# A change to a kernel

A Trainium2 kernel in raw Bass. Each change is traced through the code before it is run; then its result is given, and at the end why.

## The inputs

From the reference program:

~~~python
kernel_name = 'mk_audio_tower_d4_tok_aud1d512_r4_2a2860'
~~~

The reference program's inputs, by name, type and shape:

~~~text
x: float32 [64, 4000]
L0_attn_in_proj_w: float32 [3, 512, 128]
L0_attn_conv_w: float32 [3, 256, 4]
L0_attn_conv_b: float32 [3, 256]
L0_attn_x_proj_w: float32 [3, 64, 256]
L0_attn_dt_proj_w: float32 [3, 256, 32]
L0_attn_dt_proj_b: float32 [3, 256]
L0_attn_A_log: float32 [3, 256, 16]
L0_attn_D_param: float32 [3, 256]
L0_attn_out_proj_w: float32 [3, 128, 256]
L0_attn_ln_g: float32 [3, 128]
L0_attn_ln_b: float32 [3, 128]
L0_attn_lstm_w_ih: float32 [2, 256, 128]
L0_attn_lstm_w_hh: float32 [2, 256, 64]
L0_attn_lstm_b_ih: float32 [2, 256]
L0_attn_lstm_b_hh: float32 [2, 256]
L0_attn_fusion_w: float32 [128, 256]
L0_attn_fusion_b: float32 [128]
L0_ffn_switch_w: float32 [16, 128]
L0_ffn_switch_b: float32 [16]
L0_ffn_expert_w: float32 [16, 128, 128]
L0_ffn_expert_b: float32 [16, 128]
L1_attn_w_qkv: float32 [128, 384]
L1_attn_b_qkv: float32 [384]
L1_attn_w_proj: float32 [128, 128]
L1_attn_b_proj: float32 [128]
L1_ffn_ln1_g: float32 [128]
L1_ffn_ln1_b: float32 [128]
L1_ffn_Wr: float32 [128, 64]
L1_ffn_codebook: float32 [64, 64]
L1_ffn_W1: float32 [64, 128, 512]
L1_ffn_b1: float32 [64, 512]
L1_ffn_W2: float32 [64, 512, 128]
L1_ffn_b2: float32 [64, 128]
L1_ffn_Ws1: float32 [128, 256]
L1_ffn_bs1: float32 [256]
L1_ffn_Ws2: float32 [256, 128]
L1_ffn_bs2: float32 [128]
L1_ffn_ffln_g: float32 [128]
L1_ffn_ffln_b: float32 [128]
L1_ffn_Wf1: float32 [128, 512]
L1_ffn_bf1: float32 [512]
L1_ffn_Wf2: float32 [512, 128]
L1_ffn_bf2: float32 [128]
L2_attn_L_param: float32 [128, 64]
L2_attn_P_left: float32 [128, 64, 2]
L2_attn_P_right: float32 [128, 2, 64]
L2_attn_B: float32 [128, 64]
L2_attn_C: float32 [128, 64]
L2_attn_D: float32 [128]
L2_attn_log_dt: float32 [128, 1]
L2_ffn_Ws: float32 [128, 8]
L2_ffn_bs: float32 [8]
L2_ffn_W1: float32 [8, 128, 512]
L2_ffn_b1: float32 [8, 512]
L2_ffn_W2: float32 [8, 512, 128]
L2_ffn_b2: float32 [8, 128]
L3_attn_Wq: float32 [128, 128]
L3_attn_Wk: float32 [128, 128]
L3_attn_Wv: float32 [128, 128]
L3_ffn_router_w: float32 [128, 8]
L3_ffn_router_b: float32 [8]
L3_ffn_Wi: float32 [8, 128, 512]
L3_ffn_Wh: float32 [8, 128, 512]
L3_ffn_b: float32 [8, 512]
L3_ffn_Wo: float32 [8, 128, 128]
L3_ffn_bo: float32 [8, 128]
~~~

## The kernel

This version passes the check below. Parts that the changes do not touch are left out, as marked.

~~~python
import concourse.bass as bass
from concourse import mybir
from contextlib import ExitStack, contextmanager
import numpy as np
F32 = mybir.dt.float32
BF16 = mybir.dt.bfloat16
F16 = mybir.dt.float16
I32 = mybir.dt.int32
U32 = mybir.dt.uint32
ALU = mybir.AluOpType
ACT = mybir.ActivationFunctionType
AX = mybir.AxisListType
NB = 64
S = 33
# ... lines 15 to 19 left out
BANK = 512
# ... lines 21 to 26 left out
        self.eng, self.sem, self.n, self.at = eng, sem, 0, None
# ... lines 28 to 38 left out
        self.at = None
# ... lines 40 to 51 left out
def sbuf(nc, ctx, name, shape, dt=F32):
    return ctx.enter_context(nc.sbuf_tensor(unique(nc, name), shape, dt))
def psum(nc, ctx, name, shape, dt=F32):
# ... lines 55 to 59 left out
def stage(nc, names):
    Retired.entered += 1
    number = Retired.entered
    held = ExitStack()
    sems = [held.enter_context(nc.semaphore(unique(nc, n))) for n in names.split()]
    yield sems
    for s in sems:
        nc.gpsimd.sem_clear(s)
    for last, old in [r for r in Retired.waiting if r[0] < number]:
        old.close()
    Retired.waiting = [r for r in Retired.waiting if r[0] >= number] + [(Retired.entered, held)]
# ... lines 71 to 78 left out
LNU = [424, 424, 424, 420, 420]
# ... lines 80 to 85 left out
def layernorm(nc, cst, src, dst, gain=None, shift=None, fetch=()):
    with ExitStack() as ctx:
# ... lines 88 to 91 left out
        rstd = sbuf(nc, ctx, "rstd", [128, n, LNU[0]], F32)
        (centered, copied, squared_act, squared_dve, var_ready, logged, rstd_ready, scaled, shifted, fetched) = ctx.enter_context(
            stage(nc, "centered copied squared_act squared_dve var_ready logged rstd_ready scaled shifted fetched"))
# ... lines 95 to 112 left out
        def _(pe):
            def center(c):
                nc.tensor.matmul(cen(c), cst["cen"], part(src, c), start=True, stop=True).then_inc(centered, 1)
            def var(c):
# ... lines 117 to 119 left out
                nc.tensor.matmul(var_ps[:, c % 3, 0:LNU[c]], cst["avg"], squares(c), start=True, stop=True).then_inc(var_ready, 1)
# ... lines 121 to 132 left out
        def _(act):
            def square(c):
                act.wait_ge(centered, c + 1)
                nc.scalar.activation(squares(c), cen(c), ACT.Square).then_inc(squared_act, 1)
            def root(c):
                act.wait_ge(var_ready, c + 1)
                r = rstd[:, c, 0:LNU[c]]
                nc.scalar.activation(r, var_ps[:, c % 3, 0:LNU[c]], ACT.Ln, bias=cst["eps"]).then_inc(logged, 1)
                act.wait_ge(logged, c + 1)
                nc.scalar.activation(r, r, ACT.Exp, scale=-0.5).then_inc(rstd_ready, 1)
# ... lines 143 to 150 left out
        def _(dve):
# ... lines 152 to 156 left out
            def scale(c):
                dve.wait_ge(rstd_ready, c + 1)
# ... lines 159 to 169 left out
def layernorm_twice(nc, cst, src, once, twice, gain, shift, cols, fetch):
    with ExitStack() as ctx:
# ... lines 172 to 175 left out
        rstd = sbuf(nc, ctx, "rstd", [128, n, 2, LNU[0]], F32)
# ... lines 177 to 199 left out
        def _(pe):
            def center(c):
                nc.tensor.matmul(cen(c), cst["cen"], part(src, c), start=True, stop=True).then_inc(centered, 1)
            def var(c):
# ... lines 204 to 206 left out
                nc.tensor.matmul(var_ps[:, c % 3, 0:LNU[c]], cst["avg"], squares(c), start=True, stop=True).then_inc(var_ready, 1)
# ... lines 208 to 219 left out
        def _(act):
            def square(c):
                act.wait_ge(centered, c + 1)
                nc.scalar.activation(squares(c), cen(c), ACT.Square).then_inc(squared_act, 1)
            def root(c):
                act.wait_ge(var_ready, c + 1)
                v, r = var_ps[:, c % 3, 0:LNU[c]], rstd[:, c, :, 0:LNU[c]]
                nc.scalar.activation(r[:, 0, :], v, ACT.Ln, bias=cst["eps"]).then_inc(logged, 1)
                nc.scalar.activation(r[:, 1, :], v, ACT.Ln, scale=1.0 + EPS, bias=eps2[:, :]).then_inc(logged_twice, 1)
                act.wait_ge(logged, c + 1)
                act.wait_ge(logged_twice, c + 1)
                nc.scalar.activation(r, r, ACT.Exp, scale=-0.5).then_inc(rstd_ready, 1)
# ... lines 232 to 243 left out
        def _(dve):
# ... lines 245 to 249 left out
            def scale(c):
                dve.wait_ge(rstd_ready, c + 1)
# ... lines 252 to 314 left out
SQ = 13
SEQS = [13, 13, 13, 13, 12]
NSC = len(SEQS)
SCW = SQ * S
NI = NL * NSC
# ... lines 320 to 323 left out
KAPPA = 2.0 ** -26
# ... lines 325 to 327 left out
PER_ITEM = 3
LSTM_ITEMS = S // PER_ITEM
def item(j):
    l, c = j // NSC, j % NSC
    return l, c * SCW, SEQS[c] * S
def by_seq(ap):
    return ap.rearrange("p (b s) -> p b s", s=S)
def mamba_lstm(nc, cst, w_dram, cw_dram, lstm_dram, xn, m, hT, norm):
    with ExitStack() as ctx:
        def sb(name, shape, dt=F32):
            return sbuf(nc, ctx, name, shape, dt)
# ... lines 339 to 346 left out
        edge = sb("edge", [128, 5])
        u = sb("u", [128, 2, 2, SCW])
        sz = sb("sz", [128, 3, 2, SCW])
        dt = sb("dt", [128, 2, 2, SCW])
        du = sb("du", [128, 2, 2, SCW])
        xd = sb("xd", [DTR + 2 * DST + 1, 2, SCW])
        mag = sb("mag", [128, 2, SCW])
        e = sb("e", [128, 2, SCW])
        low = sb("low", [128, 2, SCW])
        pos = sb("pos", [128, 2, SCW])
# ... lines 357 to 363 stand in the diff
        dBu = sb("dBu", [128, 2, 2 * SCW])
        hst = sb("hst", [128, HR, 2 * SCW])
        wih = sb("wih", [128, 4, 2, H2])
        whh = sb("whh", [128, 4, 2, H2])
        lb = sb("lb", [128, 3, 4])
        fw = sb("fw", [128, 2, D])
        fb = sb("fb", [128, 1])
# ... lines 371 to 375 left out
        bc_rows = nc.dram_tensor(unique(nc, "bc_rows"), [3, 2 * DST, SCW], F32, kind="Internal").ap()
        dA = psum(nc, ctx, "dA", [128, 2, 2 * BANK], F32)
        py = psum(nc, ctx, "py", [128, 2, BANK], F32)
        side = psum(nc, ctx, "side", [128, BANK], F32)
        gate_ps = psum(nc, ctx, "gate_ps", [128, BANK], F32)
        pre = gate_ps[:, 0:4 * NB].rearrange("p (g b) -> p g b", b=NB)
        act3 = gate_ps[:, 4 * NB:7 * NB].rearrange("p (g b) -> p g b", b=NB)
        (w_loaded, cw_loaded, l_loaded, l_zeroed, ones_set, edge_set, built_first, built, chain, x_ready, u_raw, z_ready, z_raw, u_gated,
         z_gated, xd_ready, xd_done, rows_stored) = ctx.enter_context(
            stage(nc, "w_loaded cw_loaded l_loaded l_zeroed ones_set edge_set built_first built act_chain x_ready u_raw z_ready z_raw u_gated "
                      "z_gated xd_ready xd_done rows_stored"))
        (d_ready, mag_ready, d_read, e_ready, capped, w_ready, sq_w_ready, ln_ready, low_logged, low_ready, high_ready, dt_done, du_done) = ctx.enter_context(
# ... lines 388 to 395 stand in the diff
        c_loaded = ctx.enter_context(stage(nc, " ".join(f"c_loaded{k}" for k in range(NBS))))
        block = ctx.enter_context(nc.Block())
        def W(l, name, a=0, n=None):
            at, width = MW[name]
            return w[:, l, at + a:at + (width if n is None else a + n)]
        def source(j):
            l, at, n = item(j)
# ... lines 403 to 405 left out
        def bank(j, what):
            if j == 0 and what in ("d0", "d1"):
                return py[:, int(what[1]), :]
            if j < 2 and what in ("x1", "z0"):
                return py[:, 0 if what == "x1" else 1, :]
            return gate_ps[:, :] if j < 2 and what == "z1" else side[:, :]
        @block.sync
        def _(sp):
# ... lines 414 to 420 left out
            def store(j):
                l, at, n = item(j)
                sp.wait_ge(xd_done, j + 1)
# ... lines 424 to 436 left out
            for j in range(NI):
                l, at, n = item(j)
                for k in range(NGR):
# ... lines 440 to 448 left out
                    if k == (1 if j else 2) and j + 1 < NI:
# ... lines 450 to 453 left out
        def _(pe):
            def mm(out, weight, moving, **kw):
                return nc.tensor.matmul(out, weight, moving, **kw)
            def project(j, k):
                l, at, n = item(j)
                if k == 3 or k == 5:
                    h = (k - 3) // 2
                    if h == 0:
                        if l >= 1:
                            pe.wait_ge(w_loaded, 16 * (NL - 1))
                        if l >= 1:
                            pe.wait_ge(built, DCV * l)
                        elif j >= 1:
                            pe.wait_ge(built_first, DCV)
                        if l >= 1:
# ... lines 469 to 476 stand in the diff
                        pe.wait_ge(u_raw, 2 * j - 3)
                    for r in range(DCV):
                        if j == 0 and h == 0:
                            pe.wait_ge(built_first, r + 1)
                        o = by_seq(bank(j, f"x{h}")[:, 0:n])[:, :, r:S]
                        last = mm(o, wt[:, l % 2, DCV - 1 - r, h * 128:h * 128 + 128], by_seq(source(j))[:, :, 0:S - r],
                                  start=(r == 0), stop=(r == DCV - 1), skip_group_check=True)
                    last.then_inc(x_ready, 1)
                if k == 7 or k == 8:
                    h = k - 7
                    if j == 1:
                        if h == 0:
                            pe.wait_ge(d_read, 2)
                        else:
                            pe.wait_ge(z_gated, 1)
                    elif j >= 2:
# ... lines 493 to 496 left out
                    mm(bank(j, f"z{h}")[:, 0:n], W(l, "wi", DIN + h * 128, 128), source(j), start=True,
                       stop=True).then_inc(z_ready, 1)
                if k == 11:
                    if j >= 2:
                        pe.wait_ge(z_gated, j + 1)
                    pe.wait_ge(u_gated, j + 1)
                    for h in range(2):
                        last = mm(side[0:64, 0:n], W(l, "xp", h * 64, 64), u[:, j % 2, h, 0:n], start=(h == 0), stop=(h == 1))
                    last.then_inc(xd_ready, 1)
            def delta(j, h):
                l, at, n = item(j)
# ... lines 508 to 517 stand in the diff
                    pe.wait_ge(d_read, 2 * j + 1)
                mm(bank(j, f"d{h}")[:, 0:n], W(l, "dw", h * 128, 128)[0:DTR + 2 * DST + 1, :], xd[:, j % 2, 0:n],
                   start=True, stop=True).then_inc(d_ready, 1)
            def back(j, k):
# ... lines 522 to 530 stand in the diff
                    for h in range(2):
                        last = mm(side[:, 0:n], wop[:, l, h, :], yz[:, h, 0:n], start=False, stop=(h == 1))
                    last.then_inc(cent_ready, 1)
                if k == 15:
                    pe.wait_ge(sq_ready, j + 1)
                    pe.wait_ge(cent_kept, j + 1)
                    mm(side[:, 0:n], cst["avg"], sq[:, 0:n], start=True, stop=True).then_inc(var_ready, 1)
# ... lines 538 to 544 stand in the diff
                    l, h = p // 2, p % 2
                    last = mm(side[:, (p % 4) * 128:(p % 4) * 128 + 128], W(l, "wo", h * 128, 128), cen[:, :],
                              start=True, stop=True, skip_group_check=True)
                last.then_inc(wop_ready, 1)
            xs = xn[:, :].rearrange("p (b s) -> p s b", s=S)
            def lstm(t):
                if t == 0:
# ... lines 552 to 565 left out
            def fuse(c):
# ... lines 567 to 569 left out
                if c == NSC - 1:
                    pe.wait_ge(y_gated, NI)
# ... lines 572 to 575 left out
                pe.wait_ge(m_done, LAST + c + 1)
                mm(o, fw[:, 0, :], m[:, at:at + n], start=False, stop=True).then_inc(fused, 1)
            def add(g):
                j, k = g // DST, g % DST
                l, at, n = item(j)
# ... lines 581 to 594 left out
                project(0, k)
            delta(0, 0)
            delta(0, 1)
            for k in (3, 5, 7, 8, 11):
                project(1, k)
            lstm(0)
            for g in range(NI * DST):
# ... lines 602 to 619 stand in the diff
                    lstm(PER_ITEM * (j + 1))
            add(NI * DST - 1)
            back(NI - 1, 12)
            back(NI - 1, 15)
            fuse(NSC - 2)
            fuse(NSC - 1)
        @block.scalar
        def _(act):
            a = nc.scalar.activation
            link = Chain(act, chain)
            def opened(j):
                l, at, n = item(j)
                for h in range(2):
                    act.wait_ge(x_ready, 2 * j + h + 1)
                    last = a(u[:, j, h, 0:n], bank(j, f"x{h}")[:, 0:n], ACT.Silu, bias=W(l, "cb", h, 1))
                last.then_inc(u_gated, 1)
                for h in range(2):
                    act.wait_ge(z_ready, 2 * j + h + 1)
                    last = a(sz[:, j, h, 0:n], bank(j, f"z{h}")[:, 0:n], ACT.Silu)
                last.then_inc(z_gated, 1)
            def project(j, k):
                l, at, n = item(j)
                b = j % 2
                if k == 7 or k == 8:
# ... lines 644 to 648 left out
                    a(u[:, b, h, 0:n], side[:, 0:n], ACT.Identity, bias=W(l, "cb", h, 1)).then_inc(u_raw, 1)
                if k == 10:
# ... lines 651 to 653 left out
                    a(sz[:, j % 3, 0, 0:n], side[:, 0:n], ACT.Copy).then_inc(z_raw, 1)
                if k == 11:
                    nc.scalar.preload_act_table_set("silu_and_others")
# ... lines 657 to 659 left out
                    a(sz[:, j % 3, 0, 0:n], sz[:, j % 3, 0, 0:n], ACT.Silu)
                    act.wait_ge(z_ready, 2 * j + 2)
                    a(sz[:, j % 3, 1, 0:n], side[:, 0:n], ACT.Silu).then_inc(z_gated, 1)
                    nc.scalar.preload_act_table_set("exp_and_others" if j - 2 < LSTM_ITEMS - 1 else "natural_log_exp_and_others")
                if k == 14:
                    act.wait_ge(xd_ready, j + 1)
                    if j >= 2:
# ... lines 667 to 706 stand in the diff
                    act.wait_ge(cent_ready, j + 1)
                    if j >= 1:
                        act.wait_ge(var_ready, j)
# ... lines 710 to 720 stand in the diff
                    a(m[:, at:at + n], m[:, at:at + n], ACT.Identity, bias=W(l, "b")).then_inc(m_done, 1)
            def keep_centered_weights(part):
                act.wait_ge(wop_ready, part + 1)
                if part == 0:
                    a(wop[:, 0:2, :, :], side[:, :].rearrange("p (l h d) -> p l h d", l=2, h=2), ACT.Copy).then_inc(wop_kept, 1)
                else:
                    a(wop[:, 2, :, :], side[:, 0:256].rearrange("p (h d) -> p h d", h=2), ACT.Copy).then_inc(wop_kept, 1)
            def lstm_gates(t):
# ... lines 729 to 731 left out
                for g in range(3):
                    a(act3[:, g, :], pre[:, g, :], ACT.Tanh, scale=0.5, bias=lb[:, 2, g:g + 1])
                a(cz[:, 0, :], pre[:, 3, :], ACT.Tanh, bias=lb[:, 0, 3:4]).then_inc(gated, 1)
# ... lines 735 to 737 left out
            def lstm_keep(t):
                act.wait_ge(r_ready, t + 1)
                for d in range(2):
                    p = slice(d * H2, (d + 1) * H2)
                    last = a(hs[p, t if d == 0 else S - 1 - t, :], hr[p, t % 2, :], ACT.Copy)
                last.then_inc(hs_kept, 1)
            def decay(g):
                j, k = g // DST, g % DST
                l, at, n = item(j)
                if k == 0:
                    act.wait_ge(dt_done, j + 1)
                if g >= 2:
                    act.wait_ge(h_ready, g - 1)
                for h in range(2):
                    o = by_seq(dA[:, g % 2, h * n:h * n + n])[:, :, 1:S]
                    last = a(o, by_seq(dt[:, j % 2, h, 0:n])[:, :, 1:S], ACT.Exp,
                             scale=negA[:, l, h * DST + k:h * DST + k + 1])
                last.then_inc(dA_ready, 1)
            def constants(l):
                link(a(negA[:, l, :], W(l, "alog"), ACT.Exp))
                link(a(negA[:, l, :], negA[:, l, :], ACT.Copy, scale=-1.0))
                for h in range(2):
                    a(diag[:, l, h, :], cst["ident"], ACT.Copy, scale=W(l, "dp", h, 1)).then_inc(diag_ready, 1)
            nc.scalar.preload_act_table_set("silu_and_others")
            act.wait_ge(edge_set, 5)
# ... lines 763 to 771 stand in the diff
            a(fw[:, 1, :], fw[:, 1, :], ACT.Copy, scale=0.5).then_inc(lw_ready, 1)
            act.wait_ge(bias_set, 1)
            a(lb[:, 2, :], lb[:, 0, :], ACT.Copy, scale=0.5).then_inc(lw_ready, 1)
            constants(0)
            act.wait_ge(dA_zeroed, 1)
            decay(0)
            decay(1)
            nc.scalar.preload_act_table_set("silu_and_others")
            opened(1)
            nc.scalar.preload_act_table_set("exp_and_others")
# ... lines 782 to 787 left out
            decay(4)
            for g in range(NI * DST):
                j, k = g // DST, g % DST
                l, at, n = item(j)
                if g >= 5:
                    decay(g)
                t = PER_ITEM * j
# ... lines 795 to 838 stand in the diff
        def _(dve):
            v = nc.vector
            for r in reversed(range(DCV)):
                v.tensor_tensor(wt[:, 0, r, :], W(0, "wi", 0, DIN), cw[:, r, :], ALU.mult).then_inc(built_first, 1)
            v.memset(xd[DTR + 2 * DST:DTR + 2 * DST + 1, :, :], 1.0).then_inc(ones_set, 1)
            v.memset(dA[:, :, :], 0.0).then_inc(dA_zeroed, 1)
            v.memset(cz[:, 1, :], 0.0)
            def soften(j):
                l, at, n = item(j)
                dve.wait_ge(ln_ready, j + 1)
                dve.wait_ge(d_read, 2 * j + 2)
                v.tensor_tensor(e[:, :, 0:n], pos[:, :, 0:n], e[:, :, 0:n], ALU.add).then_inc(high_ready, 1)
                dve.wait_ge(low_ready, j + 1)
                dve.wait_ge(high_ready, j + 1)
                v.tensor_tensor(dt[:, j % 2, :, 0:n], e[:, :, 0:n], low[:, :, 0:n], ALU.max).then_inc(dt_done, 1)
                dve.wait_ge(dt_done, j + 1)
# ... lines 855 to 858 left out
            def gate(j):
# ... lines 860 to 862 left out
                if j >= 1:
                    dve.wait_ge(cent_ready, j)
                v.tensor_tensor(yz[:, :, 0:n], sz[:, j % 3, :, 0:n], py[:, :, 0:n], ALU.mult).then_inc(y_gated, 1)
            def back(j):
                l, at, n = item(j)
                dve.wait_ge(rstd_ready, j + 1)
                dve.wait_ge(cent_kept, j + 1)
                v.scalar_tensor_tensor(out=m[:, at:at + n], in0=cent[:, 0:n], scalar=W(l, "g"), in1=rstd[:, 0:n],
                                       op0=ALU.mult, op1=ALU.mult).then_inc(m_scaled, 1)
# ... lines 872 to 939 left out
        def _(pool):
# ... lines 941 to 948 left out
            for at, value in enumerate((BELOW_ONE, KAPPA / 2, -KAPPA * KAPPA / 6, LOG_KAPPA, CAP)):
                g_.memset(edge[:, at:at + 1], value).then_inc(edge_set, 1)
# ... lines 951 to 954 left out
            for g in range(NI * DST):
# ... lines 956 to 960 left out
                if k == 10:
                    if j + 1 < NI:
                        pool.wait_ge(du_done, j + 2)
                    if j >= 2:
                        pool.wait_ge(m_scaled, j - 1)
# ... lines 966 to 973 left out
AT = 2 * S
# ... lines 975 to 981 left out
def channel_attention(nc, cst, a, x, hT, norm):
    with ExitStack() as ctx:
        def sb(name, shape, dt=F32):
            return sbuf(nc, ctx, name, shape, dt)
# ... lines 986 to 1017 left out
        def _(pe):
# ... lines 1019 to 1049 left out
            def back(u):
                pe.wait_ge(out_kept, u + 1)
                if u >= 1:
                    pe.wait_ge(added, u)
                nc.tensor.matmul(pf[:, 0:UW], w[:, 3 * D:4 * D], oT[:, u % 2, :], start=True, stop=True).then_inc(projected, 1)
# ... lines 1055 to 1065 left out
        def _(act):
            link = Chain(act, ac)
            def exp(u):
# ... lines 1069 to 1071 left out
                nc.scalar.activation(sc[:, u % 2, :, :].rearrange("p s n -> p (s n)"), ps[:, u % 2, :], ACT.Exp).then_inc(exped, 1)
            def square(u):
# ... lines 1074 to 1076 left out
                nc.scalar.activation(sq[:, :, :, :], qk[:, u % 2, :, :, :], ACT.Square).then_inc(squared, 1)
            def keep_v(u):
# ... lines 1079 to 1081 left out
                nc.scalar.activation(vT[:, u % 4, :], pv[:, 0:UW], ACT.Identity, bias=cols[:, 0:1]).then_inc(v_kept, 1)
            def keep_out(u):
# ... lines 1084 to 1086 left out
                nc.scalar.activation(oT[:, u % 2, :], po[:, u % 2, 0:UW], ACT.Copy).then_inc(out_kept, 1)
            def root(u):
                act.wait_ge(summed, u + 1)
                link(nc.scalar.activation(r[:, u % 2, :], r[:, u % 2, :], ACT.Ln))
                nc.scalar.activation(r[:, u % 2, :], r[:, u % 2, :], ACT.Exp, scale=-0.5).then_inc(r_ready, 1)
# ... lines 1092 to 1163 left out
def frame_attention(nc, cst, a, x, hT, norm):
    with ExitStack() as ctx:
        def sb(name, shape, dt=F32):
            return sbuf(nc, ctx, name, shape, dt)
# ... lines 1168 to 1247 left out
        def _(act):
            def keep(u):
                for to, p, made, kept in ((qT, pq, q_made, q_kept), (kT, pk, k_made, k_kept)):
# ... lines 1251 to 1253 left out
                    nc.scalar.activation(to[:, u % 2, :], p[:, 0:UW], ACT.Copy, scale=D ** -0.5 if to is qT else 1.0).then_inc(kept, 1)
# ... lines 1255 to 1257 left out
                nc.scalar.activation(vx[:, u % 4, :, :].rearrange("p t n -> p (t n)"), pv[:, :], ACT.Copy).then_inc(v_kept, 1)
# ... lines 1259 to 1264 left out
            def keep_turned(u):
# ... lines 1266 to 1268 left out
                nc.scalar.activation(pT[:, u % 2, :, :], tiles(pt), ACT.Copy).then_inc(pT_ready, 1)
# ... lines 1270 to 1313 left out
        def sb(name, shape, dt=F32):
            return sbuf(nc, ctx, name, shape, dt)
# ... lines 1316 to 1322 left out
class PrepareTaps:
    def __init__(self, nc, ctx, taps, a):
        def sb(name, shape, dt=F32):
            return sbuf(nc, ctx, name, shape, dt)
# ... lines 1327 to 1341 left out
    def act(self, act, j):
        if j == 0:
# ... lines 1344 to 1347 left out
            self.nc.scalar.activation(L, L, ACT.Exp).then_inc(self.exped, 1)
# ... lines 1349 to 1433 left out
def state_space(nc, cst, taps, x, hT):
    with ExitStack() as ctx:
        diag = sbuf(nc, ctx, "diag", [128, PE_TAPS, 128])
        y = sbuf(nc, ctx, "y", [128, NT])
        py = psum(nc, ctx, "py", [128, 8, BANK])
# ... lines 1439 to 1443 left out
        def _(act):
            for t in range(PE_TAPS):
                nc.scalar.activation(diag[:, t, :], cst["ident"], ACT.Copy, scale=taps.dots[:, t, 2:3]).then_inc(diag_ready, 1)
# ... lines 1447 to 1494 left out
def moe(nc, cst, a, key, x, out, pre, F, act_fn, prob, capacity=None, code=None, shared=None, beside=None, late=False):
# ... lines 1496 to 1504 left out
    iota, iota16, low, index, tri, trash = (cst[n] for n in ("iota", "iota16", "low", "index", "tri", "trash"))
# ... lines 1506 to 1510 left out
    with ExitStack() as ctx:
        def sb(name, shape, dt=F32):
            return sbuf(nc, ctx, name, shape, dt)
# ... lines 1514 to 1527 left out
        with ExitStack() as c1:
# ... lines 1529 to 1585 left out
            def _(pe):
# ... lines 1587 to 1635 left out
                pe.wait_ge(e_ready, 1)
# ... lines 1637 to 1646 left out
            def _(act):
                def keep(g):
                    t0, t1 = groups[g]
                    act.wait_ge(rows_turned, g + 1)
                    nc.scalar.activation(rows[:, t0:t1, :], P[0:TT, g % 2, 0:(t1 - t0) * D].rearrange("p (t d) -> p t d", d=D),
                                         ACT.Copy).then_inc(rows_kept, 1)
                if beside is not None:
                    beside.load(act)
                if shared is not None:
                    nc.scalar.activation(b2s[:, :], cb2, ACT.Copy, scale=SHARED_SCALE).then_inc(b2_ready, 1)
                for g in range(NG):
                    if code is not None:
                        act.wait_ge(r_ready, g + 1)
                        nc.scalar.activation(r[:, g * RC:(g + 1) * RC], Q[0:DR, g % 3, 0:RC], ACT.Copy).then_inc(r_kept, 1)
                for g in range(NG):
                    keep(g)
                if shared is not None:
                    nc.scalar.preload_act_table_set("silu_and_others")
                    act.wait_ge(b2_ready, 1)
                    def keep_base(c):
                        act.wait_ge(down, c + 1)
                        nc.scalar.activation(base[:, c * SHW:(c + 1) * SHW], P[:, c % 2, 0:SHW], ACT.Identity, scale=SHARED_SCALE,
                                             bias=b2s[:, :]).then_inc(base_kept, 1)
# ... lines 1670 to 1682 left out
                nc.scalar.activation(t, t, ACT.Exp).then_inc(exped, 1)
                for k in range(K):
                    at = slice(k * NTT, (k + 1) * NTT)
                    act.wait_ge(t_marked, k + 1)
                    nc.scalar.activation(planes[:, at, 0, :], oht[:, at, :], ACT.Copy, scale=index[:, 1:2]).then_inc(p_marked, 1)
            @block.vector
            def _(dve):
# ... lines 1690 to 1745 left out
                v.tensor_scalar(ef[:, :], ef[:, :], float(E - 1), None, ALU.min).then_inc(e_ready, 1)
# ... lines 1747 to 1792 left out
        with ExitStack() as c1:
# ... lines 1794 to 1796 left out
            back = 1 if F else 0
# ... lines 1798 to 1808 left out
            loaded = [s.sem for s in cst["y_back"]] if late else c1.enter_context(stage(nc, " ".join(f"loaded{g}" for g in range(NG))))
# ... lines 1810 to 1972 left out
            def _(act):
                def hidden(j):
# ... lines 1975 to 1977 left out
                    for f in range(FC):
                        last = nc.scalar.activation(eh[:, j % 3, f, :], ph[:, j % 2, f * ST:(f + 1) * ST], act_fn,
                                                    bias=wb[:, j % UN, W1 + W2 + f:W1 + W2 + f + 1])
# ... lines 1981 to 1983 left out
                for j in range(NTILE):
                    if F:
                        hidden(j)
                    if j >= 2 and j % 2 == 0 and j // 2 <= NG:
                        t0, t1 = groups[j // 2 - 1]
                        act.wait_ge(shares_turned, j // 2)
                        nc.scalar.activation(cT[:, t0 * TT:t1 * TT], pc[0:E, 0:(t1 - t0) * TT], ACT.Copy).then_inc(shares_kept, 1)
# ... lines 1991 to 1995 left out
def moe_pair(nc, cst, a, key, x, out, pre, F, act_fn, code, shared, beside):
# ... lines 1997 to 2005 left out
    iota, iota16, low, index, tri, trash = (cst[n] for n in ("iota", "iota16", "low", "index", "tri", "trash"))
# ... lines 2007 to 2009 left out
    with ExitStack() as ctx:
        def sb(name, shape, dt=F32):
            return sbuf(nc, ctx, name, shape, dt)
# ... lines 2013 to 2025 left out
        with ExitStack() as c1:
# ... lines 2027 to 2093 left out
            def _(pe):
# ... lines 2095 to 2180 left out
                pe.wait_ge(e_ready, 1)
# ... lines 2182 to 2193 left out
            def _(act):
                def keep(g):
                    t0, t1 = groups[g]
                    act.wait_ge(rows_turned, g + 1)
                    nc.scalar.activation(rows[:, t0:t1, :], P[0:TT, g % 2, 0:(t1 - t0) * D].rearrange("p (t d) -> p t d", d=D),
                                         ACT.Copy).then_inc(rows_kept, 1)
                beside.load(act)
                nc.scalar.activation(tri16[:, :], tri, ACT.Copy).then_inc(tri_ready, 1)
                nc.scalar.activation(b2s[:, :], cb2, ACT.Copy, scale=SHARED_SCALE).then_inc(b2_ready, 1)
                for g in range(NG):
                    c = slice(groups[g][0] * TT, groups[g][1] * TT)
                    act.wait_ge(r_ready, g + 1)
                    nc.scalar.activation(r[:, c], Q[0:DR, g % 3, 0:c.stop - c.start], ACT.Copy).then_inc(r_kept, 1)
# ... lines 2207 to 2210 left out
                def keep_base(c):
                    act.wait_ge(down, c + 1)
                    nc.scalar.activation(base[:, c * SHW:(c + 1) * SHW], P[:, c % 2, 0:SHW], ACT.Identity, scale=SHARED_SCALE,
                                         bias=b2s[:, :]).then_inc(base_kept, 1)
# ... lines 2215 to 2227 left out
                for k in range(K):
                    at = slice(k * NTT, (k + 1) * NTT)
                    act.wait_ge(t_marked, k + 1)
                    nc.scalar.activation(planes[:, at, 0, :], oht[:, at, :], ACT.Copy, scale=index[:, 1:2]).then_inc(p_marked, 1)
            @block.vector
            def _(dve):
# ... lines 2234 to 2263 left out
                v.tensor_scalar(ef[:, :], ef[:, :], float(E - 1), None, ALU.min).then_inc(e_ready, 1)
# ... lines 2265 to 2301 left out
        with ExitStack() as c1:
# ... lines 2303 to 2305 left out
            back = 1 if F else 0
# ... lines 2307 to 2480 left out
            def _(act):
                def hidden(j):
# ... lines 2483 to 2485 left out
                    for f in range(FC):
                        last = nc.scalar.activation(eh[:, j % 3, f, :], ph[:, j % 2, f * ST:(f + 1) * ST], act_fn,
                                                    bias=wb[:, j % UN, W1 + W2 + f:W1 + W2 + f + 1])
# ... lines 2489 to 2491 left out
                for j in range(NTILE):
                    if F:
                        hidden(j)
                    if j >= 2 and j % 2 == 0 and j // 2 <= NG:
                        t0, t1 = groups[j // 2 - 1]
                        act.wait_ge(shares_turned, j // 2)
                        nc.scalar.activation(cT[:, t0 * TT:t1 * TT], pc[0:E, 0:(t1 - t0) * TT], ACT.Copy).then_inc(shares_kept, 1)
# ... lines 2499 to 2506 left out
def switch_dense(nc, cst, a, x, hT, wr, rb, keep_t, b2, we, sel, beside):
# ... lines 2508 to 2511 left out
    iota, low, tri = (cst[n] for n in ("iota", "low", "tri"))
    with ExitStack() as ctx:
        def sb(name, shape, dt=F32):
            return sbuf(nc, ctx, name, shape, dt)
# ... lines 2516 to 2525 left out
        through = sb("through", [TT, E, NTT])
# ... lines 2527 to 2553 left out
        before, each = (turned[0:TT, b, 0:NTT * E] for b in range(2))
# ... lines 2555 to 2629 left out
        def _(act):
            beside.load(act)
            nc.scalar.activation(ident16[:, :], cst["ident"][0:TT, 0:TT], ACT.Copy).then_inc(ident_kept, 1)
            for g in range(NG):
                act.wait_ge(oh_turned, g + 1)
                nc.scalar.activation(turned_to(mask16, g), turned[0:E, g % 3, 0:width(g)],
                                     ACT.Copy).then_inc(mask_kept, 1)
            act.wait_ge(exp_ready, 1)
            nc.scalar.activation(cand[:, :, :], cand[:, :, :], ACT.Exp).then_inc(exped, 1)
# ... lines 2639 to 2820 left out
PERB = 6
# ... lines 2822 to 2826 left out
def lstm_experts(nc, cst, a, weights, x, hT, norm):
    with ExitStack() as ctx:
        def sb(name, shape, dt=F32):
            return sbuf(nc, ctx, name, shape, dt)
# ... lines 2831 to 2835 left out
        wi, wh, scale = weights
        xs = sb("xs", [128, 2, TS, BP], F16)
        with ExitStack() as c1:
            w = sbuf(nc, c1, "w", [128, LE])
            rb = sbuf(nc, c1, "rb", [AT, LE])
            bias = sbuf(nc, c1, "b", [128, 6 * PERB])
# ... lines 2842 to 2856 left out
        py = psum(nc, ctx, "py", [128, BANK])
# ... lines 2858 to 2866 left out
        def col(z, e):
            bank, c = pair(z, e)
# ... lines 2869 to 2885 left out
        def _(pe):
# ... lines 2887 to 2892 left out
            def product(q, t, u, z_, e, wp, rhs):
                bank, c = col(z_, e)
# ... lines 2895 to 3017 left out
        self.nc, self.cst = nc, cst
        self.w, self.scale = (wi, wh), scale
# ... lines 3020 to 3037 left out
        both = psum(self.nc, ctx, "ps", [128, BANK])
# ... lines 3039 to 3061 left out
        link, v, mx, row, k, kf, scale = self.link, self.nc.vector, self.mx, self.row, self.k, self.kf, self.scale
# ... lines 3063 to 3113 left out
def prepare_experts(nc, cst, tables, x, w, rb, wT, xs, bias, bz, scale, bo, hT):
# ... lines 3115 to 3118 left out
    with ExitStack() as ctx:
        def sb(name, shape, dt=F32):
            return sbuf(nc, ctx, name, shape, dt)
# ... lines 3122 to 3136 left out
        iota, low = cst["iota"][0:AT, :], cst["low"][0:AT, :]
# ... lines 3138 to 3216 left out
        at = i % HH // HD * HD
# ... lines 3218 to 3244 left out
        cst[n] = t[:, :]
    def norm(fetch=()):
        layernorm(nc, cst, hT, xn, fetch=fetch)
# ... lines 3248 to 3262 left out
def lay_out_rest(I, f):
# ... lines 3264 to 3274 left out
    def experts(w1, b1, w2):
        E, _, F = w1.shape
# ... lines 3277 to 3293 left out
    for q in range(2):
        for z in range(4):
            for e in range(HE):
                bank, c = pair(z, e)
# ... lines 3298 to 3323 left out
        cst, constants = {}, []
# ... lines 3325 to 3341 left out
    I = {k: np.asarray(v) for k, v in inp.items()}
# ... lines 3343 to 3348 left out
        at, width = MW[name]
# ... lines 3350 to 3384 left out
~~~

## The check

Each version is built for the chip and then run in the instruction-level simulator with its race detector on. The run must end, and the outputs must be finite and agree with the reference within bounds. A version can fail by a data race, a semaphore race, a deadlock, NaN or inf, wrong values, a read of memory that it has not written, or a refusal by the build. The simulator fills memory that was never written with NaN and refuses most reads of bytes that still belong to an earlier tile.

## Change 1, to the kernel above

~~~diff
--- before.py
+++ after.py
@@ -357,7 +357,6 @@
         yz = sb("yz", [128, 2, SCW])
         cent = sb("cent", [128, SCW])
         sq = sb("sq", [128, SCW])
-        var = sb("var", [128, SCW])
         rstd = sb("rstd", [128, SCW])
         Bs = sb("Bs", [128, NBS, BG, SCW])
         Cs = sb("Cs", [128, NBS, BG, SCW])
@@ -388,8 +387,8 @@
             stage(nc, "d_ready mag_ready d_read e_ready capped w_ready sq_w_ready ln_ready low_logged low_ready high_ready dt_done du_done"))
         (dA_zeroed, dBu_ready, dA_ready, h_ready, weighed, y_added, y_gated) = ctx.enter_context(
             stage(nc, "dA_zeroed dBu_ready dA_ready h_ready weighed y_added y_gated"))
-        (wop_ready, wop_kept, cent_ready, cent_kept, sq_ready, var_ready, var_kept, var_logged, rstd_ready, m_scaled, m_done) = ctx.enter_context(
-            stage(nc, "wop_ready wop_kept cent_ready cent_kept sq_ready var_ready var_kept var_logged rstd_ready m_scaled m_done"))
+        (wop_ready, wop_kept, cent_ready, cent_kept, sq_ready, var_ready, var_read, rstd_ready, m_scaled, m_done) = ctx.enter_context(
+            stage(nc, "wop_ready wop_kept cent_ready cent_kept sq_ready var_ready var_read rstd_ready m_scaled m_done"))
         (diag_ready, bias_set, lw_ready, gates_ready, gated, prods_ready, c_ready, tc_ready, r_ready, hs_kept, fused, fused_added) = ctx.enter_context(
             stage(nc, "diag_ready bias_set lw_ready gates_ready gated prods_ready c_ready tc_ready r_ready hs_kept fused fused_added"))
         b_loaded = ctx.enter_context(stage(nc, " ".join(f"b_loaded{k}" for k in range(NBS))))
@@ -469,8 +468,12 @@
                             pe.wait_ge(m_done, j - NSC + 1)
                         if j == 1:
                             pe.wait_ge(xd_done, 1)
-                        if j >= 2:
-                            pe.wait_ge(d_read, 2 * j)
+                        elif j == 2:
+                            pe.wait_ge(d_read, 4)
+                        elif j == 3:
+                            pe.wait_ge(wop_kept, 2)
+                        elif j >= 4:
+                            pe.wait_ge(var_read, j - 3)
                     elif j == 1:
                         pe.wait_ge(d_read, 1)
                     elif j >= 2:
@@ -508,10 +511,6 @@
                 if h == 0:
                     pe.wait_ge(ones_set, 1)
                     pe.wait_ge(xd_done, j + 1)
-                    if j == 2:
-                        pe.wait_ge(wop_kept, 2)
-                    if j >= 3:
-                        pe.wait_ge(var_kept, j - 2)
                 elif j == 0:
                     pe.wait_ge(z_gated, 1)
                 else:
@@ -522,9 +521,9 @@
                 l, at, n = item(j)
                 if k == 12:
                     pe.wait_ge(xd_done, min(j + 4, NI))
-                    pe.wait_ge(d_read, 2 * min(j + 3, NI))
+                    pe.wait_ge(d_read, 2 * min(j + 4, NI))
                     if j >= 1:
-                        pe.wait_ge(var_kept, j)
+                        pe.wait_ge(var_read, j)
                     mm(side[:, 0:n], cen[:, :], source(j), start=True, stop=False)
                     pe.wait_ge(y_gated, j + 1)
                     pe.wait_ge(wop_kept, 2)
@@ -538,7 +537,7 @@
             def center_weights(part):
                 if part == 0:
                     pe.wait_ge(w_loaded, 16 * (NL - 1))
-                    pe.wait_ge(xd_done, 3)
+                    pe.wait_ge(d_read, 6)
                 else:
                     pe.wait_ge(wop_kept, 1)
                 for p in ((0, 1, 2, 3), (4, 5))[part]:
@@ -602,18 +601,22 @@
                 j, k = g // DST, g % DST
                 if g >= 1:
                     add(g - 1)
-                if k in (0, 1) and j + 1 < NI:
-                    delta(j + 1, k)
+                if j == 0 and k in (0, 1):
+                    delta(1, k)
                 if (k == 6 or k == (2 if j else 3)) and j < LSTM_ITEMS:
                     lstm(PER_ITEM * j + (2 if k == 6 else 1))
+                if k == 1 and j >= 2:
+                    back(j - 2, 15)
                 if j + 2 < NI:
                     project(j + 2, k)
+                    if k in (12, 13):
+                        delta(j + 2, k - 12)
                 if j == NI - 1:
                     back(j - 1, {8: 12, 11: 15}.get(k))
-                elif j >= 1:
-                    back(j - 1, k)
-                elif k in (12, 15):
-                    center_weights((k - 12) // 3)
+                elif k == 15 and j >= 1:
+                    back(j - 1, 12)
+                elif (j, k) in ((0, 15), (1, 1)):
+                    center_weights(j)
                 if k == 13 and j >= LAST + 2:
                     fuse(j - LAST - 2)
                 if k == 14 and j + 1 < LSTM_ITEMS:
@@ -667,40 +670,75 @@
                         act.wait_ge(rows_stored, 16 * (j - 1))
                         act.wait_ge(d_ready, 2 * (j - 1))
                     a(xd[0:64, b, 0:n], side[0:64, 0:n], ACT.Copy).then_inc(xd_done, 1)
-            def delta(j, k):
+            def magnitude(j, h):
                 l, at, n = item(j)
-                if k == 3 or k == 4:
-                    h = k - 3
-                    act.wait_ge(d_ready, 2 * j + h + 1)
-                    if j >= 1:
-                        act.wait_ge(dt_done, j)
-                    a(mag[:, h, 0:n], bank(j, f"d{h}")[:, 0:n], ACT.Abs).then_inc(mag_ready, 1)
-                    a(pos[:, h, 0:n], bank(j, f"d{h}")[:, 0:n], ACT.Relu).then_inc(d_read, 1)
+                act.wait_ge(d_ready, 2 * j + h + 1)
+                if j >= 1:
+                    act.wait_ge(dt_done, j)
+                a(mag[:, h, 0:n], bank(j, f"d{h}")[:, 0:n], ACT.Abs).then_inc(mag_ready, 1)
+                a(pos[:, h, 0:n], bank(j, f"d{h}")[:, 0:n], ACT.Relu).then_inc(d_read, 1)
+            def small_exp(j):
+                l, at, n = item(j)
+                act.wait_ge(mag_ready, 2 * j + 2)
+                a(e[:, :, 0:n], mag[:, :, 0:n], ACT.Exp, scale=-1.0).then_inc(e_ready, 1)
+            def large_exp(j):
+                l, at, n = item(j)
+                a(low[:, :, 0:n], mag[:, :, 0:n], ACT.Relu, scale=-1.0, bias=edge[:, 4:5]).then_inc(capped, 1)
+                act.wait_ge(capped, j + 1)
+                a(low[:, :, 0:n], low[:, :, 0:n], ACT.Exp, scale=-1.0, bias=edge[:, 4:5]).then_inc(w_ready, 1)
+            def square_large(j):
+                l, at, n = item(j)
+                act.wait_ge(w_ready, j + 1)
+                a(low[:, :, 0:n], low[:, :, 0:n], ACT.Square, scale=KAPPA, bias=edge[:, 1:2]).then_inc(sq_w_ready, 1)
+            def log_large(j):
+                l, at, n = item(j)
+                act.wait_ge(sq_w_ready, j + 1)
+                a(low[:, :, 0:n], low[:, :, 0:n], ACT.Ln, bias=edge[:, 2:3]).then_inc(low_logged, 1)
+            def log_small(j):
+                l, at, n = item(j)
+                act.wait_ge(e_ready, j + 1)
+                a(e[:, :, 0:n], e[:, :, 0:n], ACT.Ln, bias=edge[:, 0:1]).then_inc(ln_ready, 1)
+            def low_step(j):
+                l, at, n = item(j)
+                act.wait_ge(low_logged, j + 1)
+                a(low[:, :, 0:n], low[:, :, 0:n], ACT.Exp, scale=-0.5, bias=edge[:, 3:4]).then_inc(low_ready, 1)
+            def steps(j, k):
+                if k == 15:
+                    magnitude(j, 0)
+                if k == 0:
+                    magnitude(j, 1)
+                    small_exp(j)
+                if k == 1:
+                    large_exp(j)
+                if k == 2:
+                    square_large(j)
+                if k == 3:
+                    log_large(j)
                 if k == 4:
-                    act.wait_ge(mag_ready, 2 * j + 2)
-                    a(e[:, :, 0:n], mag[:, :, 0:n], ACT.Exp, scale=-1.0).then_inc(e_ready, 1)
+                    log_small(j)
+                if k == 7:
+                    low_step(j)
+            def steps_in_first(k):
+                if k == 3:
+                    magnitude(1, 0)
+                if k == 4:
+                    magnitude(1, 1)
+                    small_exp(1)
                 if k == 5:
-                    a(low[:, :, 0:n], mag[:, :, 0:n], ACT.Relu, scale=-1.0, bias=edge[:, 4:5]).then_inc(capped, 1)
-                    act.wait_ge(capped, j + 1)
-                    a(low[:, :, 0:n], low[:, :, 0:n], ACT.Exp, scale=-1.0, bias=edge[:, 4:5]).then_inc(w_ready, 1)
-                    act.wait_ge(w_ready, j + 1)
-                    a(low[:, :, 0:n], low[:, :, 0:n], ACT.Square, scale=KAPPA, bias=edge[:, 1:2]).then_inc(sq_w_ready, 1)
-            def steps(j, k):
-                l, at, n = item(j)
+                    large_exp(1)
+                if k == 6:
+                    square_large(1)
                 if k == 7:
-                    act.wait_ge(sq_w_ready, j + 1)
-                    a(low[:, :, 0:n], low[:, :, 0:n], ACT.Ln, bias=edge[:, 2:3]).then_inc(low_logged, 1)
-                    act.wait_ge(e_ready, j + 1)
-                    a(e[:, :, 0:n], e[:, :, 0:n], ACT.Ln, bias=edge[:, 0:1]).then_inc(ln_ready, 1)
+                    log_large(1)
                 if k == 8:
-                    act.wait_ge(low_logged, j + 1)
-                    a(low[:, :, 0:n], low[:, :, 0:n], ACT.Exp, scale=-0.5, bias=edge[:, 3:4]).then_inc(low_ready, 1)
-            def logs(d):
+                    log_small(1)
+                    low_step(1)
+            def log_var(d):
                 l, at, n = item(d)
-                act.wait_ge(var_kept, d + 1)
+                act.wait_ge(var_ready, d + 1)
                 if d >= 1:
                     act.wait_ge(m_scaled, d)
-                a(rstd[:, 0:n], var[:, 0:n], ACT.Ln, bias=cst["eps"]).then_inc(var_logged, 1)
+                a(rstd[:, 0:n], side[:, 0:n], ACT.Ln, bias=cst["eps"]).then_inc(var_read, 1)
             def back(j, k):
                 l, at, n = item(j)
                 if k == 0:
@@ -710,11 +748,8 @@
                         act.wait_ge(m_scaled, j)
                     a(sq[:, 0:n], side[:, 0:n], ACT.Square).then_inc(sq_ready, 1)
                     a(cent[:, 0:n], side[:, 0:n], ACT.Copy).then_inc(cent_kept, 1)
-                if k == 2:
-                    act.wait_ge(var_ready, j + 1)
-                    a(var[:, 0:n], side[:, 0:n], ACT.Copy).then_inc(var_kept, 1)
                 if k == 8:
-                    act.wait_ge(var_logged, j + 1)
+                    act.wait_ge(var_read, j + 1)
                     a(rstd[:, 0:n], rstd[:, 0:n], ACT.Exp, scale=-0.5).then_inc(rstd_ready, 1)
                 if k == 12:
                     act.wait_ge(m_scaled, j + 1)
@@ -763,9 +798,7 @@
             opened(0)
             nc.scalar.preload_act_table_set("natural_log_exp_and_others")
             project(0, 14)
-            for k in (3, 4, 5):
-                delta(0, k)
-            for k in (7, 8):
+            for k in (15, 0, 1, 2, 3, 4, 7):
                 steps(0, k)
             act.wait_ge(l_loaded, 112)
             a(whh[:, :, :, :], whh[:, :, :, :], ACT.Copy, scale=0.5).then_inc(lw_ready, 1)
@@ -795,44 +828,43 @@
                 if j < LSTM_ITEMS:
                     if k in (3, 7, 11) and g != 3:
                         lstm_cell(t + (k - 3) // 4)
-                if j >= 2 and k in (0, 2, 8, 12):
-                    back(j - 2, k)
                 if j < LSTM_ITEMS:
                     if k in (2, 6, 10) and g != 2:
                         lstm_gates(t + (k - 2) // 4)
                     if k in (4, 8, 12):
                         lstm_keep(t + (k - 4) // 4)
-                if j + 1 < NI and k in (3, 4, 5):
-                    delta(j + 1, k)
+                swaps = (7, 8) if j == 0 else (3, 5) if j < LSTM_ITEMS else ()
+                if swaps and k == swaps[0]:
+                    nc.scalar.preload_act_table_set("natural_log_exp_and_others")
+                if k == 15 and j + 2 < NI:
+                    steps(j + 2, k)
+                elif j == 0:
+                    steps_in_first(k)
+                elif j + 1 < NI:
+                    steps(j + 1, k)
+                if j >= 2 and k in (2, 8, 12):
+                    back(j - 2, 0 if k == 2 else k)
+                if j >= 2 and k == 5:
+                    log_var(j - 2)
+                if swaps and k == swaps[1]:
+                    nc.scalar.preload_act_table_set("exp_and_others")
                 if j + 2 < NI:
                     project(j + 2, k)
-                if k == 7 and j < LSTM_ITEMS:
-                    nc.scalar.preload_act_table_set("natural_log_exp_and_others")
-                if k in (7, 8) and j + 1 < NI:
-                    steps(j + 1, k)
-                if k == 7 and j >= 2:
-                    logs(j - 2)
-                if k == 9 and j < LSTM_ITEMS:
-                    nc.scalar.preload_act_table_set("exp_and_others")
                 if j == NI - 1 and k == 10:
                     back(NI - 2, 0)
                 if j == NI - 1 and k == 13:
-                    back(NI - 2, 2)
-                    logs(NI - 2)
+                    log_var(NI - 2)
                 if j == NI - 1 and k == 14:
                     back(NI - 2, 8)
                 if j < NL - 1 and k == 9:
                     if j == 0:
                         act.wait_ge(w_loaded, 16 * (NL - 1))
                     constants(j + 1)
-                if j == 0 and k == 15:
-                    keep_centered_weights(0)
-                if j == 1 and k == 1:
-                    keep_centered_weights(1)
+                if j == 1 and k in (2, 4):
+                    keep_centered_weights((k - 2) // 2)
             back(NI - 2, 12)
-            for k in (0, 2):
-                back(NI - 1, k)
-            logs(NI - 1)
+            back(NI - 1, 0)
+            log_var(NI - 1)
             for k in (8, 12):
                 back(NI - 1, k)
         @block.vector
~~~

### Trace

1. Hunks in order.
 - SBUF `var` [128, SCW] goes.
 - The semaphore list loses `var_kept` and `var_logged` and gains `var_read`; 10 names face 10 names.
 - PE `project` k=3: the wait before writing bank `side` becomes `d_read` 4 (j=2), `wop_kept` 2 (j=3), or `var_read` j-3.
 - PE `delta` h=0 loses its `wop_kept` and `var_kept` waits.
 - PE `back` k=12: `d_read` 2*min(j+4, NI), `var_read` j.
 - `center_weights(0)` waits for `d_read` 6.
 - PE loop: `delta(j+2)` at k=12, 13; `back(j-2,15)` at k=1; `back(j-1,12)` at k=15; `center_weights` at (0,15) and (1,1).
 - ACT: `delta`/`steps`/`logs` split into `magnitude` through `low_step`, `steps`, `steps_in_first`, `log_var`; `back` loses k=2.
 - ACT prologue, main loop (table swaps, dispatch) and tail are redrawn.

2. Constants. `center_weights` covers p = 0..5 with `l = p // 2`, so NL = 3, and NI = 3*5 = 15. k reaches 15 and the schedule fits DST = 16. Items are 0..14.

3. Does `log_var` cover the removed copy? `a(rstd.., side.., ACT.Ln, bias=cst["eps"]).then_inc(var_read, 1)` waits `var_ready` d+1. ScalarE may read PSUM. The following Exp waits `var_read` j+1, and `rstd` reuse waits `m_scaled` d. The RAW and WAR are both held.

4. `side` in a middle trip, j=5. PE (5,1) writes var(3) after `sq_ready` 4 and `cent_kept` 4. PE (5,3) writes x0 of item 7 after `var_read` 4, which is log_var(3) at ACT (5,5). PE (5,12) writes delta(7,0) after `xd_done` 8, the read of the xd rows that `side` then holds. PE (5,13) waits `d_read` 15, the read of half 0 at ACT (5,15). PE (5,15) writes cent(4) after `d_read` 2*8 = 16, which is `magnitude(7,1)` at ACT (6,0). Every overwrite follows its read.

5. First trips. PE (0,3) waits `d_read` 4, from `steps_in_first(4)`. PE (0,15) waits `d_read` 6: items 0, 1 and 2, the last at ACT (1,0). PE (1,1) waits `wop_kept` 1 from ACT (1,2). PE (1,3) waits `wop_kept` 2 from ACT (1,4). Each has a producer.

6. Can PE and ACT block each other? The widest lag is PE k waiting on ACT k+2: (j,3) on (j,5), (j,12) on (j,14), (j,13) on (j,15). ACT `decay(g)` waits `h_ready` g-1, which needs h of g-2. For PE (j,3), add(16j+2) is issued and h(16j+3) is needed. The older PE k=5 wait `u_raw` 2j-3 on ACT k=7 has this same distance, with add(4) issued and h(5) needed. DVE ring waits are left out; no cycle appears in the printed lines.

7. Buffers `mag`, `pos`, `e`, `low` are single. `magnitude(j)` waits `dt_done` j, so the softening of item j-1 has consumed `pos`, `e` and `low`, and its waits on `ln_ready` and `low_ready` put the ACT reads of `mag` before it. `small_exp` waits `mag_ready` 2j+2, `square_large` waits `w_ready`, `log_large` waits `sq_w_ready`, `log_small` waits `e_ready`, and `low_step` waits `low_logged`. Their in-place chains are held when each runs once per item.

8. Table swaps. For 1 <= j < 11 the log set is in force from k=3 to the end of k=5, covering `log_large`, `log_small` and `log_var`. `lstm_cell` at k=3 precedes the preload, and `lstm_gates` at k=6 follows the return. For j=0 the range is 7 to 8, matching `steps_in_first`. The Trainium skill's ScalarE page says one set may hold both exp and ln, so decays inside the window still find Exp.

9. Does each item run its steps once? The dispatch is:
 `if k == 15 and j + 2 < NI: steps(j + 2, k)`, `elif j == 0`, `elif j + 1 < NI: steps(j + 1, k)`.
 At j=12, k=15: 14 < 15, so `magnitude(14, 0)` runs, and at (13,0) `magnitude(14, 1)` follows. `d_read` reaches 30.
 At j=13, k=15: j+2 = 15 is not below 15, j is not 0, and j+1 = 14 < 15 holds. This calls `steps(14, 15)`, whose `if k == 15: magnitude(j, 0)` runs a second time for item 14.
 At j=14 neither arm runs.

10. What does the extra call touch? It waits `d_ready` 29, already 30 since PE (12,13), and `dt_done` 14, already met for item 13. Neither blocks. It then reads `bank(14, "d0")`, which is `side`, twice (Abs and Relu), and writes `mag` and `pos` half 0. `d_read` goes to 31.

11. Who uses `side` then? PE (13,1) wrote var(11), read by ACT (13,5). PE (13,15) calls `back(12, 12)`: waits are `xd_done` 15, `d_read` 30, `var_read` 12, then `mm(side[:, 0:n], cen[:, :], source(j), ...)` and the `wop` products after `y_gated` 13. `d_read` 30 was reached at ACT (13,0), and `var_read` 12 at ACT (13,5). None waits for the ACT read at (13,15), which would be `d_read` 31.
 In the other direction, ACT (13,15) has `decay(223)` waiting `h_ready` 222, a DVE event, and no `cent_ready` 13; that comes at ACT (14,2). So PE's write of cent(12) and ACT's read of `side` are unordered both ways, in one bank and the same partitions. The PSUM page of the Trainium skill says that TensorE writing while ScalarE reads one bank and quadrant is a collision.

12. Is it also a value fault? The stray `mag` has no later consumer, and `pos` is needed only by `soften(14)`. That soften's DVE slot is left out, so a `pos` overlap stays unsettled. The extra `d_read` count starves no wait, as the largest asked is 30.

13. Tail: `back(13,12)` at PE (14,8) waits `var_read` 13, and `back(14,12)` waits 14. Both are supplied by `log_var` at (14,5) and (14,13). No hang there.

14. Weighing: the middle schedule closes, but the dispatch falls through at (13,15) and repeats `magnitude(14, 0)`, whose read of `side` nothing orders against the cent(12) matmuls. This pair lacks order on every schedule. The forecast is a data race, detected on `side`; finite outputs would probably match otherwise.

Verdict before the run: it fails with a data race (chance of passing: 5 in 100).

### Result

The version failed with a data race.

~~~text
PsumBankConflict: PSUM bank conflict (core 0): PE WRITE(side_316) and the earlier Activation READ(side_316) both use PSUM bank 6, partitions 0-31, and nothing orders them: the earlier instruction is Activation instruction #1041 and engine PE is only synchronized with Activation instructions through #1039.
Prior Instruction I-4572 : ACT Activation out=[dt.float32@pos_294_set:[[858, 128], [1, 396]]] in=[dt.float32@side_316_set:[[512, 128], [1, 396]], 0, 1, 0] func=ActivationFunctionType.Relu  update:S[d_read_338]++1
Current Instruction I-2617 :  PE Matmult wait:S[var_read_362]>=12 out=[dt.float32@side_316_set:[[512, 128], [1, 429]]] in=[dt.float32@m_153_set+858:[[2112, 128], [1, 429]], dt.float32@cen_283_set:[[128, 128], [1, 128]]] start_tensor_calc=True stop_tensor_calc=False tile_size=(128, 128) tile_position=(0, 0) 
~~~

## Trying a fix

Step 9 found this: at (13,15) the dispatch falls through to `steps(14, 15)`. The message's ACT Relu #1041, 396 wide, is its second read of `side_316`; PE's `var_read` 12 Matmult, 429 wide, is cent(12), synchronized only through #1039. The last arm must exclude k=15.

~~~diff
--- before.py
+++ after.py
@@ -841,5 +841,5 @@
                 elif j == 0:
                     steps_in_first(k)
-                elif j + 1 < NI:
+                elif k < 15 and j + 1 < NI:
                     steps(j + 1, k)
                 if j >= 2 and k in (2, 8, 12):
~~~

Item 14 keeps its one `magnitude(14, 0)` at (12,15), and PE's `d_read` 30 before cent(12) then covers every read of `side` by the deltas. No wait asks for 31, so the lost increment starves nothing. Trips 0 to 12 keep their calls. What remains is the unexercised tail: var(12) to var(14), their logs, and the left-out `fuse` lines, where a second conflict could still show; the printed waits look complete. Chance of passing: 88 in 100.

The patched version passed the check.

The run confirms that excluding k=15 from the last arm removes the reported conflict and that no second fault shows in the simulator; the patched version was not run on a chip. It cures the fault: the repeated reads are gone, no wait is added, and no part of the change or overlap is given up. The tail and the left-out `fuse` lines passed only as part of the whole, and no hunk was tested alone.

## Why change 1 failed

The deciding rule is in the message, one bank and the same partitions with nothing ordering the two accesses, and in the Trainium skill's PSUM page: a TensorE write beside a ScalarE read of one bank and quadrant raises `PSUM_COLLISION`, with status 1004 and wrong read data. A chip is therefore exposed whenever the two overlap in time; not run.

Before the change, `if j + 1 < NI and k in (3, 4, 5):` was the only call of `delta` in the ACT loop and had no later arm to fall into. Each half of an item had its Abs and its Relu run once, and the `d_read` count that PE waited for covered every such read.

The trace in hindsight. The forecast was right. Step 9 decided it by running j=12, 13 and 14 at k=15, and step 11 named the reported pair, with waits 30 and 12 against a needed 31.

Step 2's DST = 16 rests on a line that is left out. Step 6 leaves out the DVE waits, and step 12 leaves the `pos` overlap unsettled. Step 14's "finite outputs would probably match otherwise" is a guess that no run of the failing version shows.

The patched version passes with the rest of the change intact. That settles, for the simulator, the shifted `side` waits of steps 4 and 5 and the cycle doubt of step 6. The table swaps of step 8 rest on the reading, since no message shows that the check looks at the active table set. It has no second `magnitude(14, 0)`, so the `pos` doubt is gone there too.

To carry over. When a pipelined loop's dispatch joins a step test and a bounds test with `and` ahead of an `elif`, run the last iterations by hand: where the bound fails, a later arm may take the same step and repeat work that no semaphore count of the other engine covers.
